# Stack of graph convolution, masked attention, aggregated MLP and graph attention

A Trainium2 kernel in raw Bass, and a series of changes to it. Each change is traced through the code, then its result is given.

The kernel makes two passes over 32 graphs of 512 nodes with 256 features. `first_pass` computes the graph convolution, stores `pre_bn` and `x_res` to DRAM and accumulates `sum_o` and `sum_sq` for the batch norm; its slots alternate by the parity of the graph. `second_pass` interleaves two streams on the engine that calls it: `a`, an eight-head masked attention for graph g, and `b`, an aggregation with an MLP followed by a four-head graph attention, for graph g - 1. PE fills the PSUM tensors `pair`, `obank` and `bank`, VectorE and ScalarE empty them, GpSimd takes powers and sums, and the sync engine moves data. Ordering between engines is by hand-placed semaphores: `Signal.upto(g, k)` turns a graph and a count within it into a threshold, using the declared number of increments per graph.

## The inputs

The reference program's inputs, by name, type and shape:

~~~text
x: float32 [32, 512, 256]
adj: float32 [32, 512, 512]
L0_gnn_W: float32 [256, 256]
L0_gnn_b: float32 [256]
L0_gnn_bn_weight: float32 [256]
L0_gnn_bn_bias: float32 [256]
L0_gnn_res_weight: float32 []
L1_gnn_Wq: float32 [256, 256]
L1_gnn_Wk: float32 [256, 256]
L1_gnn_Wv: float32 [256, 256]
L1_gnn_Wo: float32 [256, 256]
L1_gnn_bo: float32 [256]
L2_gnn_epsilon: float32 []
L2_gnn_W1: float32 [256, 1024]
L2_gnn_b1: float32 [1024]
L2_gnn_rms_weight: float32 [1024]
L2_gnn_W2: float32 [1024, 256]
L2_gnn_b2: float32 [256]
L3_gnn_W: float32 [256, 256]
L3_gnn_a: float32 [4, 128]
~~~

## The kernel

This version passes the check below. Parts that the changes do not touch are left out, as marked.

~~~python
import concourse.bass as bass
from concourse import mybir
from contextlib import ExitStack
import numpy as np
P = 128
G, N, D = 32, 512, 256
T = N // P
K = D // P
H1, DH1 = 8, 32
HID = 1024
KH = HID // P
H3, DH3 = 4, 64
LN_EPS, BN_EPS, RMS_EPS = 1e-5, 1e-5, 1e-6
MASKED = -1e30
SLOPE = 0.2
ROW_SHIFT = 3 * DH1
A_FILLS = 19
O_FILLS = 1 + H1
B_FILLS = 11
class Signal:
    def __init__(self, sem, per, unit=1):
        self.sem, self.per, self.unit = sem, per * unit, unit
    def upto(self, g, k):
        return self.sem, g.loop * (g.step * self.per) + (g.off * self.per + k * self.unit)
class Graph:
    def __init__(self, loop, off=0, step=1):
        self.loop, self.off, self.step = loop, off, step
    def plus(self, n):
        return Graph(self.loop, self.off + n, self.step)
# ... lines 30 to 33 left out
    def index(self):
        return self.loop * self.step + self.off
    def below(self, n):
        return isinstance(self.loop, int) and self.index() < n
def first(g):
    return g.below(1)
def merged(a, b):
    order = [((i + 0.5) / a, "a", i) for i in range(a)] + [((i + 0.5) / b, "b", i) for i in range(b)]
    return [(s, i) for _, s, i in sorted(order)]
def gnn_stack(nc, x, adjT, w0T, b0, bn_w, bn_b, res_w, wqT, wkT, wvT, woT, bo, eps, w1, b1, rms_w, w2, b2,
              w3, att, out):
    f32, bf16, f32r = mybir.dt.float32, mybir.dt.bfloat16, mybir.dt.float32r
    ALU, ACT, AX = mybir.AluOpType, mybir.ActivationFunctionType, mybir.AxisListType
    ctx = ExitStack()
    with ctx:
        def sb(name, *shape, dt=f32):
            return ctx.enter_context(nc.sbuf_tensor(name, list(shape), dt))
        def signal(name, per=1, unit=1):
            return Signal(ctx.enter_context(nc.semaphore(name)), per, unit)
        pre_bn = nc.dram_tensor("pre_bn", [G, N, D], f32, kind="Internal").ap()
        x_res = nc.dram_tensor("x_res", [G, N, D], f32, kind="Internal").ap()
        def nodes(t, g):
            return t[g.index()].rearrange("(t p) d -> p t d", p=P)
# ... lines 57 to 90 left out
        minus_max = sb("minus_max", P, T, H1)
        shiftT = sb("shiftT", H1, N, dt=f32r)
        pT = sb("pT", P, 2, T, N)
        rden1 = sb("rden1", P, 2, T, 1)
# ... lines 95 to 105 left out
        x3 = sb("x3", P, T, D)
        v3 = sb("v3", P, T * H3, DH3 + 1)
        top = sb("top", H3, 2)
        vcol = sb("vcol", P, 2, T, H3)
        rden3 = sb("rden3", P, 2, T, 1)
        a_xbo = a_x1
        att1, att1T = a_h, a_hT
        d_h, d_hT, att3 = b_h, aggT, b_xb2
        rows_of = lambda t: t[0:H3].rearrange("p a b -> p (a b)").rearrange("p (a b) -> p a b", a=2)
        vT, uT, zz = rows_of(b_h), rows_of(aggT), rows_of(aggT)
        z8 = diag[0:H3].rearrange("p a b -> p (a b)")
        x_out = x3
        parts = pT[:, :, :, :].rearrange("p a (s k) n -> p (a s) k n", k=K)
# ... lines 119 to 121 left out
        def two(t, a, b):
            return t[:, a:b, :].rearrange("p (c a) (b d) -> p c (a b) d", c=2, d=D)
        c_at = pT
        c_x, c_xres = two(hid, 0, 4), two(hid, 4, 8)
        c_o, c_sq = two(hsq, 0, 4), two(hsq, 4, 8)
        c_h, c_hT, c_hs = a_h, a_hT, a_x1
        sum_o, sum_sq, bn_t = b_h, aggT[:, :, :].rearrange("p k (b d) -> p (k b) d", d=D), x3
        pair = [ctx.enter_context(nc.psum_tensor(f"pair{i}", [P, 2, N], f32)) for i in range(2)]
        obank = ctx.enter_context(nc.psum_tensor("obank", [P, N], f32))
        bank = [ctx.enter_context(nc.psum_tensor(f"bank{i}", [P, N], f32)) for i in range(3)]
        n_loads = 18
        weights_in = signal("weights_in", n_loads, 16)
        consts = signal("consts", 11)
        setup = signal("setup", 14)
        eps_done = signal("eps_done", 1)
        c_x_in = [signal(f"c_x_in{i}", 1, 16) for i in range(2)]
        c_at_in = [signal(f"c_at_in{i}", 1, 16) for i in range(2)]
        c_eye = signal("c_eye")
        c_deg_sum = signal("c_deg_sum")
        c_deg_in = signal("c_deg_in", 2)
        c_deg_ok = signal("c_deg_ok")
        c_pow = signal("c_pow")
        c_dis_ok = signal("c_dis_ok")
        c_hT_sum = signal("c_hT_sum")
        c_hT_ok = signal("c_hT_ok")
        c_lin = signal("c_lin")
        c_scaled = signal("c_scaled")
        c_hs_ok = signal("c_hs_ok")
        c_agg = signal("c_agg")
        c_o_ok = signal("c_o_ok")
        c_sq_ok = signal("c_sq_ok")
        c_xres_ok = signal("c_xres_ok")
        c_added = [signal(f"c_added{i}", 2) for i in range(2)]
        c_o_out = [signal(f"c_o_out{i}", 1, 16) for i in range(2)]
        c_xres_out = [signal(f"c_xres_out{i}", 1, 16) for i in range(2)]
        c_sums = signal("c_sums", 2)
        bn_steps = signal("bn_steps", 6)
        bn_pow = signal("bn_pow", 1)
        lns = {s: {n: signal(f"{s}_{n}_ok", 1 + (n == "mv")) for n in ("st", "mv", "ve", "rs", "sh", "h")} for s in "cabd"}
        a_x_in = signal("a_x_in", 2, 16)
        a_at_in = signal("a_at_in", 1, 16)
        a_x1_step = signal("a_x1_step", 3)
        a_xbo_ok = signal("a_xbo_ok")
        a_mask_ok = signal("a_mask_ok")
        a_high_ok = signal("a_high_ok", 2)
        a_qk_in = signal("a_qk_in", 24, 16)
        a_shift_in = signal("a_shift_in", H1, 16)
        a_filled = [signal(f"a_filled{i}", A_FILLS) for i in range(2)]
        a_copied = [signal(f"a_copied{i}", A_FILLS) for i in range(2)]
        o_filled = signal("o_filled", O_FILLS)
        o_copied = signal("o_copied", O_FILLS)
        a_rden = signal("a_rden", H1)
        b_at_in = signal("b_at_in", 1, 16)
        b_edge_ok = signal("b_edge_ok")
        b_eye = signal("b_eye")
        b_xb2_ok = signal("b_xb2_ok")
        b_filled = [signal(f"b_filled{i}", B_FILLS) for i in range(3)]
        b_copied = [signal(f"b_copied{i}", B_FILLS) for i in range(3)]
        b_rrms = signal("b_rrms")
        b_diag = signal("b_diag")
        b_norm = signal("b_norm", KH)
        b_tanh = signal("b_tanh", KH)
        b_act = signal("b_act", KH)
        b_top = signal("b_top", 2)
        b_z8 = signal("b_z8")
        b_zz = signal("b_zz")
        b_uT = signal("b_uT")
        b_low = signal("b_low", H3)
        b_max = signal("b_max", H3)
        b_p3 = signal("b_p3", H3)
        b_rden = signal("b_rden", H3)
        b_out = signal("b_out")
        b_stored = signal("b_stored", 1, 16)
        def a_unit(u):
            return u % 2, u // 2
        def b_unit(u):
            return u % 3, u // 3
        U_HT, U_Q, U_K, U_V, U_NAT, U_ST, U_OT, U_WO = 0, 1, 2, 3, 4, 20, 36, 37
        V_AGG, V_HID, V_MS, V_RB, V_OUT, V_HT, V_V3, V_EI, V_EJ, V_VT, V_HEAD = 0, 2, 10, 11, 12, 14, 16, 18, 19, 20, 21
        def second_pass(eng, a, b):
            order = merged(len(a), len(b))
            for f in a:
                f(Graph(0))
            with eng.Fori(1, G) as g:
                for s, i in order:
                    if s == "a":
                        a[i](Graph(g))
                    else:
                        b[i](Graph(g, -1))
            for f in b:
                f(Graph(G - 1))
        def first_pass(eng, fore, mid, back):
            fore(Graph(0), 0)
            back(Graph(0), 0)
            with eng.Fori(0, G // 2 - 1) as i:
                for o in (1, 2):
                    fore(Graph(i, o, 2), o % 2)
                    mid(Graph(i, o - 1, 2), (o - 1) % 2)
                    back(Graph(i, o, 2), o % 2)
            fore(Graph(G - 1), 1)
            mid(Graph(G - 2), 0)
            back(Graph(G - 1), 1)
            mid(Graph(G - 1), 1)
        block = ctx.enter_context(nc.Block())
        @block.sync
        def _(sp):
            def bcast(v, n):
                return v.rearrange("(a n) -> a n", a=1).broadcast_to([P, n])
            loads = [(w, s[:, :, :]) for w, s in ((w0T, w0_s), (wqT, wq_s), (wkT, wk_s), (wvT, wv_s), (woT, wo_s), (w3, w3_s),
                                               (w1, w1_s), (w2, w2_s))]
            for w, s in loads:
                sp.dma_start(s, w.rearrange("(k p) n -> p k n", p=P)).then_inc(weights_in.sem, 16)
            for v, s in ((b0, b0_s), (bo, bo_s), (b2, b2_s), (bn_w, bnw_s), (bn_b, bnb_s)):
                sp.dma_start(s[:, :], bcast(v, D)).then_inc(weights_in.sem, 16)
            sp.dma_start(resw_s[:, :], bcast(res_w, 1)).then_inc(weights_in.sem, 16)
            sp.dma_start(eps_s[:, :], bcast(eps, 1)).then_inc(weights_in.sem, 16)
            sp.dma_start(b1_s[:, :], b1).then_inc(weights_in.sem, 16)
            sp.dma_start(rms_s[:, :], rms_w).then_inc(weights_in.sem, 16)
            sp.dma_start(att_s[:, :, :].rearrange("p h d -> p (h d)"), bcast(att, H3 * 2 * DH3)).then_inc(weights_in.sem, 16)
            def load(g, par):
                if not g.below(2):
                    sp.wait_ge(*c_agg.upto(g.plus(-1), 0))
                    sp.wait_ge(*c_xres_ok.upto(g.plus(-1), 0))
                sp.dma_start(c_x[:, par], nodes(x, g)).then_inc(c_x_in[par].sem, 16)
                sp.dma_start(c_at[:, par], nodes(adjT, g)).then_inc(c_at_in[par].sem, 16)
            def store_res(g, par):
                sp.wait_ge(*c_xres_ok.upto(g, 1))
                sp.dma_start(nodes(x_res, g), c_xres[:, par]).then_inc(c_xres_out[par].sem, 16)
            def store_o(g, par):
                sp.wait_ge(*c_o_ok.upto(g, 1))
                sp.dma_start(nodes(pre_bn, g), c_o[:, par]).then_inc(c_o_out[par].sem, 16)
            load(Graph(0), 0)
            load(Graph(1), 1)
            store_res(Graph(0), 0)
            with sp.Fori(0, G // 2 - 1) as i:
                for o in (1, 2):
                    store_o(Graph(i, o - 1, 2), (o - 1) % 2)
# ... lines 259 to 278 left out
            def store(g):
                sp.wait_ge(*b_out.upto(g, 1))
                sp.dma_start(nodes(out, g), x_out[:, :, :]).then_inc(b_stored.sem, 16)
# ... lines 282 to 293 left out
            def put_shift(g):
                sp.wait_ge(*o_copied.upto(g, 1))
                for h in range(H1):
                    sp.dma_start(q_parts[ROW_SHIFT:ROW_SHIFT + 1, h, :].bitcast(f32),
                                 shiftT[h:h + 1, :].bitcast(f32)).then_inc(a_shift_in.sem, 16)
            load_a(Graph(0))
            load_b(Graph(0))
# ... lines 301 to 316 left out
        def _(pool):
            nc.gpsimd.memset(ident[:, :], 0.0).then_inc(consts.sem, 1)
            nc.gpsimd.memset(ones[:, :], 1.0).then_inc(consts.sem, 1)
            nc.gpsimd.memset(minus_half[:, :], -0.5).then_inc(consts.sem, 1)
# ... lines 321 to 328 left out
            nc.gpsimd.affine_select(out=sel3[:, :, :], in_=sel3[:, :, :], compare_op=ALU.not_equal, fill=1.0, base=0,
                                    pattern=[[-1, H3], [0, P]], channel_multiplier=1).then_inc(consts.sem, 1)
            nc.gpsimd.affine_select(out=ident[:, :], in_=ident[:, :], compare_op=ALU.not_equal, fill=1.0, base=0,
                                    pattern=[[-1, P]], channel_multiplier=1).then_inc(consts.sem, 1)
            pool.wait_ge(consts.sem, 11)
            def power(out_ap, in_ap, n):
                return nc.gpsimd.tensor_tensor(out_ap, in_ap, minus_half[:, 0:n], ALU.pow)
            def rstd(s, g):
                pool.wait_ge(*lns[s]["ve"].upto(g, 1))
                power(ln[s]["rs"][:, :, 0], ln[s]["ve"][:, :, 0], T).then_inc(lns[s]["rs"].sem, 1)
            def fore(g, par):
                pool.wait_ge(*c_deg_ok.upto(g, 1))
                power(c_deg[:, 3, :], c_deg[:, 1, :], T).then_inc(c_pow.sem, 1)
                rstd("c", g)
            def mid(g, par):
                pool.wait_ge(*c_o_ok.upto(g, 1))
                if not first(g):
                    pool.wait_ge(*c_added[1 - par].upto(g.half(), 2 * par))
                nc.gpsimd.tensor_tensor(sum_o[:, :, :], sum_o[:, :, :], c_o[:, par], ALU.add).then_inc(c_added[par].sem, 1)
                pool.wait_ge(*c_sq_ok.upto(g, 1))
                nc.gpsimd.tensor_tensor(sum_sq[:, :, :], sum_sq[:, :, :], c_sq[:, par], ALU.add).then_inc(c_added[par].sem, 1)
# ... lines 350 to 352 left out
            def a_ln(g):
                rstd("a", g)
                pool.wait_ge(*lns["a"]["h"].upto(g, 1))
                nc.gpsimd.tensor_tensor(a_xbo[:, :, :], a_x1[:, :, :], bo_s[:, None, :].broadcast_to([P, T, D]),
                                        ALU.add).then_inc(a_xbo_ok.sem, 1)
# ... lines 358 to 370 left out
        def _(act):
            def normalise(s, g, dst, src, wait=None):
                act.wait_ge(*lns[s]["sh"].upto(g, 1))
                for t in range(T):
                    i = nc.scalar.activation(dst[:, t, :], src[:, t, :], ACT.Relu, bias=ln[s]["sh"][:, t, :],
                                             scale=ln[s]["rs"][:, t, :])
                i.then_inc(lns[s]["h"].sem, 1)
            def fore(g, par):
                if not first(g):
                    act.wait_ge(*c_xres_ok.upto(g, 0))
                normalise("c", g, c_h, c_x[:, par, :, :])
                act.wait_ge(*c_hT_sum.upto(g, 1))
                nc.scalar.activation(c_hT[:, :, :], pair[0][:, :, :], ACT.Copy).then_inc(c_hT_ok.sem, 1)
            def mid(g, par):
                act.wait_ge(*c_agg.upto(g, 1))
                if not g.below(2):
                    act.wait_ge(*c_o_out[par].upto(g.half(), 0))
                    act.wait_ge(*c_added[par].upto(g.half(), 0))
                for t in range(T):
                    src = (obank if t < 2 else bank[2])[:, (t % 2) * D:(t % 2 + 1) * D]
                    i = nc.scalar.activation(c_o[:, par, t, :], src, ACT.Copy, scale=c_dis[:, par, t:t + 1])
                i.then_inc(c_o_ok.sem, 1)
                act.wait_ge(*c_o_ok.upto(g, 1))
                nc.scalar.activation(c_sq[:, par], c_o[:, par], ACT.Square).then_inc(c_sq_ok.sem, 1)
            def back(g, par):
                act.wait_ge(*c_lin.upto(g, 1))
                act.wait_ge(*c_dis_ok.upto(g, 1))
                for t in range(T):
                    i = nc.scalar.activation(c_hs[:, t, :], pair[1][:, t // 2, (t % 2) * D:(t % 2 + 1) * D], ACT.Copy,
                                             scale=c_dis[:, par, t:t + 1])
                i.then_inc(c_scaled.sem, 1)
# ... lines 402 to 415 left out
            def a_shift(g):
                act.wait_ge(*o_filled.upto(g, 1))
                nc.scalar.activation(shiftT[:, :], obank[0:H1, :], ACT.Copy).then_inc(o_copied.sem, 1)
            def a_exp(h):
                def f(g):
                    if h or not first(g):
                        act.wait_ge(*o_filled.upto(g, h))
                    for q in range(2):
                        a_take(g, U_ST + 2 * h + q, pT[:, h % 2, 2 * q:2 * q + 2, :], ACT.Exp, scale=DH1 ** -0.5)
                return f
            def b_take(g, u, dst, func=ACT.Copy, src=None, **more):
                p, n = b_unit(u)
                act.wait_ge(*b_filled[p].upto(g, n + 1))
                nc.scalar.activation(dst, bank[p][:, :] if src is None else src, func, **more).then_inc(b_copied[p].sem, 1)
            def b_hid(i):
                def f(g):
                    for t in (2 * i, 2 * i + 1):
                        p, n = b_unit(V_HID + t)
                        act.wait_ge(*b_filled[p].upto(g, n + 1))
                        nc.scalar.activation(hid[:, t, :], bank[p][:, :], ACT.Identity, bias=b1_s[:, t:t + 1])
                        nc.scalar.activation(hsq[:, t, :], bank[p][:, :], ACT.Square,
                                             bias=b1_s[:, t:t + 1]).then_inc(b_copied[p].sem, 1)
# ... lines 438 to 455 left out
                def f(g):
                    p, n = b_unit(V_HEAD + 3 * h + 1)
                    act.wait_ge(*b_filled[p].upto(g, n + 1))
                    act.wait_ge(*b_copied[V_VT % 3].upto(g, V_VT // 3 + 1))
                    if h >= 2:
                        act.wait_ge(*b_max.upto(g, h - 1))
                    for k in range(T):
                        i = nc.scalar.activation(low[:, h % 2, k, :], bank[p][:, :], ACT.Copy, scale=vcol[:, 1, k, h:h + 1])
                    i.then_inc(b_copied[p].sem, 1)
# ... lines 465 to 475 left out
        def _(dve):
            dve.wait_ge(weights_in.sem, n_loads * 16)
            dve.wait_ge(consts.sem, 11)
            nc.vector.tensor_copy(ident16[:, :], ident[:, :]).then_inc(setup.sem, 1)
            nc.vector.tensor_scalar(eps_ident[:, :], ident[:, :], eps_s[:, 0:1], None, ALU.mult).then_inc(setup.sem, 1)
            nc.vector.tensor_scalar(half_rms[:, :], rms_s[:, :], 0.5, None, ALU.mult).then_inc(setup.sem, 1)
            dve.wait_ge(setup.sem, 3)
# ... lines 483 to 494 left out
            def stats(s, g, src):
                for t in range(T):
                    i = nc.vector.bn_stats(out=ln[s]["st"][:, t, :], in_=src[:, t, :])
                i.then_inc(lns[s]["st"].sem, 1)
                dve.wait_ge(*lns[s]["st"].upto(g, 1))
                st, mv, q4 = ln[s]["st"], ln[s]["mv"], ln[s]["rs"]
                nc.vector.tensor_tensor(mv[:, :, 0], st[:, :, 1], st[:, :, 4], ALU.add)
                nc.vector.scalar_tensor_tensor(out=mv[:, :, 1], in0=st[:, :, 2], scalar=D * LN_EPS, in1=st[:, :, 5],
                                               op0=ALU.add, op1=ALU.add)
                nc.vector.tensor_tensor(ln[s]["sh"][:, :, 0], st[:, :, 1], st[:, :, 4],
                                        ALU.subtract).then_inc(lns[s]["mv"].sem, 1)
                dve.wait_ge(*lns[s]["mv"].upto(g, 1))
                nc.vector.scalar_tensor_tensor(out=q4[:, :, 0], in0=ln[s]["sh"][:, :, 0], scalar=0.25,
                                               in1=ln[s]["sh"][:, :, 0], op0=ALU.mult,
                                               op1=ALU.mult).then_inc(lns[s]["mv"].sem, 1)
                dve.wait_ge(*lns[s]["mv"].upto(g, 2))
                nc.vector.scalar_tensor_tensor(out=ln[s]["ve"][:, :, 0], in0=mv[:, :, 1], scalar=1.0 / D,
                                               in1=q4[:, :, 0], op0=ALU.mult, op1=ALU.add).then_inc(lns[s]["ve"].sem, 1)
            def shift(s, g):
                dve.wait_ge(*lns[s]["rs"].upto(g, 1))
                nc.vector.scalar_tensor_tensor(out=ln[s]["sh"][:, :, 0], in0=ln[s]["mv"][:, :, 0], scalar=-0.5,
                                               in1=ln[s]["rs"][:, :, 0], op0=ALU.mult,
                                               op1=ALU.mult).then_inc(lns[s]["sh"].sem, 1)
            def fore(g, par):
                dve.wait_ge(*c_at_in[par].upto(g.half(), 1))
                for t in range(T):
                    d = c_at[:, par, t, t * P:(t + 1) * P]
                    i = nc.vector.tensor_tensor(d, d, ident[:, :], ALU.add)
                i.then_inc(c_eye.sem, 1)
                dve.wait_ge(*c_x_in[par].upto(g.half(), 1))
                stats("c", g, c_x[:, par, :, :])
                dve.wait_ge(*c_deg_sum.upto(g, 1))
                nc.vector.tensor_scalar(c_deg[:, 0, :], bank[0][:, 0:T], 0.0, None, ALU.is_equal).then_inc(c_deg_in.sem, 1)
                dve.wait_ge(*c_deg_in.upto(g, 1))
                nc.vector.tensor_scalar(c_deg[:, 2, :], c_deg[:, 0, :], -1.0, 1.0, ALU.mult, ALU.add).then_inc(c_deg_in.sem, 1)
                nc.vector.tensor_tensor(c_deg[:, 1, :], bank[0][:, 0:T], c_deg[:, 0, :], ALU.add).then_inc(c_deg_ok.sem, 1)
                shift("c", g)
                dve.wait_ge(*c_pow.upto(g, 1))
                dve.wait_ge(*c_deg_in.upto(g, 2))
                nc.vector.tensor_tensor(c_dis[:, par, :], c_deg[:, 3, :], c_deg[:, 2, :], ALU.mult).then_inc(c_dis_ok.sem, 1)
                dve.wait_ge(*lns["c"]["h"].upto(g, 1))
                if not g.below(2):
                    dve.wait_ge(*c_xres_out[par].upto(g.half(), 0))
                nc.vector.scalar_tensor_tensor(out=c_xres[:, par], in0=c_h[:, :, :], scalar=resw_s[:, 0:1],
                                               in1=c_x[:, par], op0=ALU.mult, op1=ALU.add).then_inc(c_xres_ok.sem, 1)
            def back(g, par):
                dve.wait_ge(*c_scaled.upto(g, 1))
                dve.wait_ge(*c_dis_ok.upto(g, 1))
                for t in range(T):
                    i = nc.vector.scalar_tensor_tensor(out=c_hs[:, t, :], in0=b0_s[:, :], scalar=c_dis[:, par, t:t + 1],
                                                       in1=c_hs[:, t, :], op0=ALU.mult, op1=ALU.add)
                i.then_inc(c_hs_ok.sem, 1)
# ... lines 547 to 565 left out
            def a_ln(g):
                wide = [P, T, D]
                dve.wait_ge(*a_x_in.upto(g, 2))
                if not first(g):
                    dve.wait_ge(*lns["a"]["h"].upto(g, 0))
                    dve.wait_ge(*a_xbo_ok.upto(g, 0))
                nc.vector.tensor_tensor(a_o[:, :, :], a_o[:, :, :], bn_scale[:, None, :].broadcast_to(wide),
# ... lines 573 to 591 left out
            def a_max(h):
                def f(g):
                    for q in range(2):
                        p, n = a_unit(U_NAT + 2 * h + q)
                        dve.wait_ge(*a_filled[p].upto(g, n + 1))
                        nc.vector.tensor_reduce(minus_max[:, 2 * q:2 * q + 2, h], pair[p][:, :, :], AX.X, ALU.max,
                                                negate=True).then_inc(a_copied[p].sem, 1)
                return f
            def a_head(h):
                def f(g):
                    dve.wait_ge(*o_filled.upto(g, 2 + h))
                    o = obank[:, 0:T * (DH1 + 1)].rearrange("p (t d) -> p t d", d=DH1 + 1)
                    nc.vector.reciprocal(rden1[:, h % 2], o[:, :, DH1:DH1 + 1]).then_inc(a_rden.sem, 1)
                    dve.wait_ge(*a_rden.upto(g, h + 1))
                    nc.vector.tensor_tensor(att1[:, :, h * DH1:(h + 1) * DH1], o[:, :, 0:DH1],
                                            rden1[:, h % 2].broadcast_to([P, T, DH1]), ALU.mult).then_inc(o_copied.sem, 1)
                return f
            def a_wo(g):
# ... lines 610 to 612 left out
                if not first(g):
                    dve.wait_ge(*lns["b"]["h"].upto(g, 0))
                    dve.wait_ge(*b_xb2_ok.upto(g, 0))
                nc.vector.tensor_tensor(x_mid[:, :, :], pair[p][:, :, :].rearrange("p a (b d) -> p (a b) d", d=D),
# ... lines 617 to 638 left out
            def b_silu(g):
# ... lines 640 to 643 left out
                for t in range(KH):
                    dve.wait_ge(*b_tanh.upto(g, t + 1))
                    i = nc.vector.scalar_tensor_tensor(out=hid[:, t, :], in0=hsq[:, t, :], scalar=1.0, in1=hid[:, t, :],
                                                       op0=ALU.add, op1=ALU.mult)
                    i.then_inc(b_act.sem, 1) if t < KH - 1 else i.then_inc(b_copied[p].sem, 1)
            def b_x3(g):
                dve.wait_ge(*b_xb2_ok.upto(g, 1))
# ... lines 651 to 663 left out
            def b_factors(g):
                pi, ni = b_unit(V_EI)
                pj, nj = b_unit(V_EJ)
                dve.wait_ge(*b_filled[pj].upto(g, nj + 1))
                nc.vector.tensor_reduce(top[:, 0:1], bank[pj][0:H3, :], AX.X, ALU.max, negate=True).then_inc(b_top.sem, 1)
                dve.wait_ge(*b_top.upto(g, 1))
                nc.vector.tensor_scalar(top[:, 1:2], top[:, 0:1], SLOPE, None, ALU.mult).then_inc(b_top.sem, 1)
# ... lines 671 to 675 left out
            def b_vcol(g):
                p, n = b_unit(V_VT)
                dve.wait_ge(*b_filled[p].upto(g, n + 1))
                nc.vector.tensor_copy(vcol[:, :, :, :].rearrange("p s t h -> p (s t h)"),
                                      bank[p][:, 0:2 * T * H3]).then_inc(b_copied[p].sem, 1)
            def b_prob(h):
                def f(g):
                    p, n = b_unit(V_HEAD + 3 * h)
                    pl, nl = b_unit(V_HEAD + 3 * h + 1)
                    dve.wait_ge(*b_filled[p].upto(g, n + 1))
                    dve.wait_ge(*b_copied[pl].upto(g, nl + 1))
                    dve.wait_ge(*b_copied[V_VT % 3].upto(g, V_VT // 3 + 1))
                    for k in range(T):
                        i = nc.vector.scalar_tensor_tensor(out=low[:, h % 2, k, :], in0=bank[p][:, :],
                                                           scalar=vcol[:, 0, k, h:h + 1], in1=low[:, h % 2, k, :],
                                                           op0=ALU.mult, op1=ALU.max)
                        if k == T - 1:
                            i.then_inc(b_copied[p].sem, 1)
                    dve.wait_ge(*b_copied[p].upto(g, n + 1))
                    if h >= 2:
                        po, no = b_unit(V_HEAD + 3 * (h - 2) + 2)
                        dve.wait_ge(*b_filled[po].upto(g, no + 1))
                    nc.vector.tensor_tensor(p3T[:, h % 2], low[:, h % 2], edge[:, :, :], ALU.mult).then_inc(b_max.sem, 1)
                return f
            def b_head(h):
                def f(g):
                    p, n = b_unit(V_HEAD + 3 * h + 2)
                    dve.wait_ge(*b_filled[p].upto(g, n + 1))
                    o = bank[p][:, 0:T * (DH3 + 1)].rearrange("p (t d) -> p t d", d=DH3 + 1)
                    nc.vector.reciprocal(rden3[:, h % 2], o[:, :, DH3:DH3 + 1]).then_inc(b_rden.sem, 1)
                    dve.wait_ge(*b_rden.upto(g, h + 1))
                    nc.vector.tensor_tensor(att3[:, :, h * DH3:(h + 1) * DH3], o[:, :, 0:DH3],
                                            rden3[:, h % 2].broadcast_to([P, T, DH3]), ALU.mult).then_inc(b_copied[p].sem, 1)
# ... lines 709 to 713 left out
            def both(*fs):
                return lambda g: [f(g) for f in fs]
# ... lines 716 to 721 left out
        def _(pe):
            pe.wait_ge(weights_in.sem, n_loads * 16)
            pe.wait_ge(setup.sem, 11)
            def flip(dst, src, k):
                for t in range(T):
                    i = nc.tensor.transpose(dst[:, t * P:(t + 1) * P], src[:, t, k * P:(k + 1) * P], ident[:, :])
                return i
            def fore(g, par):
                pe.wait_ge(*c_eye.upto(g, 1))
                if not first(g):
                    pe.wait_ge(*c_deg_ok.upto(g, 0))
                for t in range(T):
                    for k in range(T):
                        i = nc.tensor.matmul(bank[0][:, t:t + 1], c_at[:, par, k, t * P:(t + 1) * P], ones[:, 0:1],
                                             start=k == 0, stop=k == T - 1)
                i.then_inc(c_deg_sum.sem, 1)
                pe.wait_ge(*lns["c"]["h"].upto(g, 1))
                if not first(g):
                    pe.wait_ge(*c_hT_ok.upto(g, 0))
                for k in range(K):
                    i = flip(pair[0][:, k, :], c_h, k)
                i.then_inc(c_hT_sum.sem, 1)
            def mid(g, par):
                pe.wait_ge(*c_hs_ok.upto(g, 1))
                if not first(g):
                    pe.wait_ge(*c_o_ok.upto(g, 0))
                for t in range(T):
                    dst = (obank if t < 2 else bank[2])[:, (t % 2) * D:(t % 2 + 1) * D]
                    for k in range(T):
                        i = nc.tensor.matmul(dst, c_at[:, par, k, t * P:(t + 1) * P], c_hs[:, k, :],
                                             start=k == 0, stop=k == T - 1)
                i.then_inc(c_agg.sem, 1)
            def back(g, par):
                pe.wait_ge(*c_hT_ok.upto(g, 1))
                if not first(g):
                    pe.wait_ge(*c_scaled.upto(g, 0))
                for t in range(T):
                    for k in range(K):
                        i = nc.tensor.matmul(pair[1][:, t // 2, (t % 2) * D:(t % 2 + 1) * D],
                                             c_hT[:, k, t * P:(t + 1) * P], w0_s[:, k, :], start=k == 0, stop=k == K - 1)
                i.then_inc(c_lin.sem, 1)
# ... lines 763 to 766 left out
            for n, s in enumerate((sum_o, sum_sq)):
                for t in range(T):
                    i = nc.tensor.matmul(obank[:, n * D:(n + 1) * D], ones[:, :], s[:, t, :], start=t == 0, stop=t == T - 1)
                i.then_inc(c_sums.sem, 1)
            pe.wait_ge(bn_steps.sem, 7)
            def a_free(g, u):
                p, n = a_unit(u)
                if n or not first(g):
                    pe.wait_ge(*a_copied[p].upto(g, n))
                return pair[p], a_filled[p].sem
# ... lines 777 to 786 left out
                def f(g):
                    for s, k in ready:
                        pe.wait_ge(*s.upto(g, k))
                    dst, full = a_free(g, u)
                    for k in range(K):
                        i = flip(dst[:, k, :], src, k)
                    i.then_inc(full, 1)
                return f
            def rows(dst, hT, w):
                for t in range(T):
                    for k in range(K):
                        i = nc.tensor.matmul(dst[:, t // 2, (t % 2) * D:(t % 2 + 1) * D], hT[:, k, t * P:(t + 1) * P],
                                             w[:, k, :], start=k == 0, stop=k == K - 1)
                return i
            def a_qkv(g):
                pe.wait_ge(*a_copied[0].upto(g, 1))
                for u, w in ((U_Q, wq_s), (U_K, wk_s)):
                    dst, full = a_free(g, u)
                    for j in range(K):
                        for k in range(K):
                            i = nc.tensor.matmul(dst[:, j, :], w[:, k, j * P:(j + 1) * P], a_hT[:, k, :],
                                                 start=k == 0, stop=k == K - 1)
                    i.then_inc(full, 1)
                dst, full = a_free(g, U_V)
                rows(dst, a_hT, wv_s).then_inc(full, 1)
            def a_nat(h):
                def f(g):
                    pe.wait_ge(*a_qk_in.upto(g, 24))
                    for q in range(2):
                        dst, full = a_free(g, U_NAT + 2 * h + q)
                        for b in range(2):
                            t = 2 * q + b
                            i = nc.tensor.matmul(dst[:, b, :], q_parts[0:ROW_SHIFT, h, t * P:(t + 1) * P],
                                                 k_parts[0:ROW_SHIFT, h, :], start=True, stop=True)
                        i.then_inc(full, 1)
                return f
            def a_shift(g):
                for p in range(2):
                    pe.wait_ge(*a_copied[p].upto(g, U_ST // 2))
                dst, full = o_free(g, 0)
                for t in range(T):
                    i = nc.tensor.transpose(dst[0:H1, t * P:(t + 1) * P], minus_max[:, t, :], ident[:, :])
                i.then_inc(full, 1)
            def a_scores(h):
                def f(g):
                    pe.wait_ge(*a_shift_in.upto(g, H1))
                    pe.wait_ge(*a_mask_ok.upto(g, 1))
                    for q in range(2):
                        dst, full = a_free(g, U_ST + 2 * h + q)
                        for b in range(2):
                            k = 2 * q + b
                            nc.tensor.matmul(dst[:, b, :], ident16[:, :], maskT[:, k, :], start=True, stop=False)
                            i = nc.tensor.matmul(dst[:, b, :], k_parts[0:ROW_SHIFT + 1, h, k * P:(k + 1) * P],
                                                 q_parts[0:ROW_SHIFT + 1, h, :], start=False, stop=True)
                        i.then_inc(full, 1)
                return f
            def a_values(h):
                def f(g):
                    for p in range(2):
                        pe.wait_ge(*a_copied[p].upto(g, U_ST // 2 + h + 1))
                    dst, full = o_free(g, 1 + h)
                    for t in range(T):
                        for k in range(T):
                            i = nc.tensor.matmul(dst[:, t * (DH1 + 1):(t + 1) * (DH1 + 1)], pT[:, h % 2, k, t * P:(t + 1) * P],
                                                 v1[:, k * H1 + h, :], start=k == 0, stop=k == T - 1)
                    i.then_inc(full, 1)
                return f
            def a_wo(g):
                pe.wait_ge(*a_copied[0].upto(g, A_FILLS))
                dst, full = a_free(g, U_WO)
                rows(dst, att1T, wo_s).then_inc(full, 1)
            def b_agg(g):
                pe.wait_ge(*lns["b"]["h"].upto(g, 1))
                pe.wait_ge(*b_eye.upto(g, 1))
                for j in range(K):
                    dst, full = b_free(g, V_AGG + j)
                    for k in range(T):
                        i = nc.tensor.matmul(dst[:, :], b_h[:, k, j * P:(j + 1) * P], b_at[:, k, :],
                                             start=k == 0, stop=k == T - 1)
                    i.then_inc(full, 1)
            def b_hid(n):
                def f(g):
                    for j in range(K):
                        pe.wait_ge(*b_copied[j].upto(g, 1))
                    for t in (2 * n, 2 * n + 1):
                        dst, full = b_free(g, V_HID + t)
                        for k in range(K):
                            i = nc.tensor.matmul(dst[:, :], w1_s[:, k, t * P:(t + 1) * P], aggT[:, k, :],
                                                 start=k == 0, stop=k == K - 1)
                        i.then_inc(full, 1)
                return f
            def b_ms(g):
# ... lines 879 to 882 left out
                for t in range(T):
                    for k in range(KH):
                        i = nc.tensor.matmul(dst[:, t:t + 1], hsq[:, k, t * P:(t + 1) * P], ones[:, 0:1],
                                             start=k == 0, stop=k == KH - 1)
                i.then_inc(full, 1)
            def b_rb(g):
                pe.wait_ge(*b_diag.upto(g, 1))
                dst, full = b_free(g, V_RB)
                nc.tensor.matmul(dst[:, :], ones[:, :], diag[:, :, :].rearrange("p t n -> p (t n)"),
                                 start=True, stop=True).then_inc(full, 1)
            def b_out2(g):
                p, n = b_unit(V_RB)
                pe.wait_ge(*b_copied[p].upto(g, n + 1))
                for q in range(2):
                    dst, full = b_free(g, V_OUT + q)
                    for t in (2 * q, 2 * q + 1):
                        for k in range(KH):
                            i = nc.tensor.matmul(dst[:, (t % 2) * D:(t % 2 + 1) * D], hid[:, k, t * P:(t + 1) * P],
                                                 w2_s[:, k, :], start=k == 0, stop=k == KH - 1)
                    i.then_inc(full, 1)
            def d_flip(g):
                pe.wait_ge(*lns["d"]["h"].upto(g, 1))
                for k in range(K):
                    dst, full = b_free(g, V_HT + k)
                    flip(dst, d_h, k).then_inc(full, 1)
            def b_v3(g):
                for j in range(K):
                    p, n = b_unit(V_HT + j)
                    pe.wait_ge(*b_copied[p].upto(g, n + 1))
                for q in range(2):
                    dst, full = b_free(g, V_V3 + q)
                    for t in (2 * q, 2 * q + 1):
                        for k in range(K):
                            i = nc.tensor.matmul(dst[:, (t % 2) * D:(t % 2 + 1) * D], d_hT[:, k, t * P:(t + 1) * P],
                                                 w3_s[:, k, :], start=k == 0, stop=k == K - 1)
                    i.then_inc(full, 1)
                for s, u in enumerate((V_EI, V_EJ)):
                    dst, full = b_free(g, u)
                    for k in range(K):
                        i = nc.tensor.matmul(dst[0:H3, :], att_w[:, s, k, :], d_hT[:, k, :], start=k == 0, stop=k == K - 1)
                    i.then_inc(full, 1)
            def b_vt(g):
                p, n = b_unit(V_EJ)
                pe.wait_ge(*b_copied[p].upto(g, n + 1))
                dst, full = b_free(g, V_VT)
                for s in range(2):
                    for t in range(T):
                        c = (s * T + t) * H3
                        i = nc.tensor.matmul(dst[:, c:c + H3], vT[:, s, t * P:(t + 1) * P], ident[0:H3, 0:H3], start=True, stop=True)
                i.then_inc(full, 1)
            def b_spread(h):
                def f(g):
                    pe.wait_ge(*b_uT.upto(g, 1))
                    for s in range(2):
                        dst, full = b_free(g, V_HEAD + 3 * h + s)
                        nc.tensor.matmul(dst[:, :], sel3[:, h, :], uT[:, s, :], start=True, stop=True).then_inc(full, 1)
                return f
            def b_values(h):
                def f(g):
                    pe.wait_ge(*b_max.upto(g, h + 1))
                    dst, full = b_free(g, V_HEAD + 3 * h + 2)
                    w = DH3 + 1
                    for t in range(T):
                        for k in range(T):
                            i = nc.tensor.matmul(dst[:, t * w:(t + 1) * w], p3T[:, h % 2, k, t * P:(t + 1) * P],
                                                 v3[:, k * H3 + h, :], start=k == 0, stop=k == T - 1)
                    i.then_inc(full, 1)
                return f
            def both(*fs):
                return lambda g: [f(g) for f in fs]
            none = lambda g: None
            a = [none, a_flip(a_h, U_HT, [(lns["a"]["h"], 1)]), a_qkv] + [a_nat(h) for h in range(H1)] + [a_shift] \
                + [a_scores(0)] + [both(a_scores(h), a_values(h - 1)) for h in range(1, H1)] \
                + [both(a_values(H1 - 1), a_flip(att1, U_OT, [(o_copied, O_FILLS)])), a_wo]
            b = [none, b_agg] + [b_hid(n) for n in range(4)] + [b_ms, b_rb, none, b_out2, none, d_flip, b_v3, none, b_vt] \
                + [b_spread(0)] + [both(b_spread(h), b_values(h - 1)) for h in range(1, H3)] + [b_values(H3 - 1)]
            second_pass(pe, a, b)
def kernel(**inputs):
    import concourse.bacc as _bacc
    from concourse.bass_utils import run_bass_kernel_spmd as _run
    i = inputs
    t2 = lambda w: w.T
    laid = {
        "x": i["x"], "adjT": i["adj"].transpose(0, 2, 1), "w0T": t2(i["L0_gnn_W"]), "b0": i["L0_gnn_b"],
        "bn_w": i["L0_gnn_bn_weight"], "bn_b": i["L0_gnn_bn_bias"], "res_w": i["L0_gnn_res_weight"].reshape(1),
# ... lines 968 to 974 left out
    aps = [nc.dram_tensor(n, a.shape, mybir.dt.from_np(a.dtype), kind="ExternalInput").ap() for n, a in arrays.items()]
    aps.append(nc.dram_tensor("out_0", (G, N, D), mybir.dt.float32, kind="ExternalOutput").ap())
# ... lines 977 to 979 left out
~~~

## The check

Each version is built for the chip and then run in the instruction-level simulator with its race detector on. The run must end, and the outputs must be finite and agree with the reference within bounds. A version can fail by a data race (a PSUM bank conflict among them), a semaphore race, a deadlock, NaN or inf, wrong values, a read of memory that it has not written, or a refusal by the build. The simulator fills memory that was never written with NaN and refuses most reads of bytes that still belong to an earlier tile.

## Change 1, to the kernel above

~~~diff
--- before.py
+++ after.py
@@ -829,7 +829,7 @@
                 i.then_inc(full, 1)
             def a_scores(h):
                 def f(g):
-                    pe.wait_ge(*a_shift_in.upto(g, H1))
+                    pe.wait_ge(*a_shift_in.upto(g, 1))
                     pe.wait_ge(*a_mask_ok.upto(g, 1))
                     for q in range(2):
                         dst, full = a_free(g, U_ST + 2 * h + q)
@@ -928,7 +928,7 @@
                 for s in range(2):
                     for t in range(T):
                         c = (s * T + t) * H3
-                        i = nc.tensor.matmul(dst[:, c:c + H3], vT[:, s, t * P:(t + 1) * P], ident[0:H3, 0:H3], start=True, stop=True)
+                        i = nc.tensor.transpose(dst[:, c:c + H3], vT[:, s, t * P:(t + 1) * P], ident[0:H3, 0:H3])
                 i.then_inc(full, 1)
             def b_spread(h):
                 def f(g):
~~~

The change makes `a_scores` wait for a count of 1 instead of `H1` on `a_shift_in`, and makes `b_vt` use `nc.tensor.transpose` instead of a matmul against `ident`. Two things are to be checked: whether row `ROW_SHIFT` of `q_parts` has landed for head `h` before `a_scores(h)` reads it, and whether each transpose leaves in `dst` the block of `vT` that `b_vcol` copies.

`put_shift` issues eight copies, one per head, from `shiftT[h:h + 1, :]` into row `ROW_SHIFT` of `q_parts`, each adding 16 to `a_shift_in`; a graph adds 128. Nothing waits between the eight, so all can be in flight together. `a_scores(h)` reads `q_parts[0:ROW_SHIFT + 1, h, :]`, which includes that row. Its threshold for graph 0 is now 16, for every h.

The Trainium skill's page "DMA: Bandwidth & Descriptors" says that a copy runs on up to 16 DMA engines that finish independently, and that copies sharing one semaphore can fill each other's count. A value of 16 can come from any of the eight, or from parts of several, so it does not say that head 0's row has landed. For heads 1 to 7 the count of 16 covers no more. Of the remaining waits, the one on `a_mask_ok` is for `maskT`, and `a_free`'s on `a_copied` follow no shift copy. The wait is a semaphore race, first met in `a_scores(0)` of `Graph(0)`.

In `b_vt`, the skill's page "TensorE: Matmul & The Clock Gate" gives a transpose as `in.T @ identity`, the product the old matmul formed, and the 32 columns that `b_vcol` copies are the same.

Verdict: it fails with a semaphore race.

Result: the version failed with a semaphore race.

~~~text
SemaphoreRace: PE (I-2105) waits for semaphore $163 a_shift_in >= 16, which can be met by SP (I-177) (incremented it to 16) and also by SP (I-180) (incremented it to 64): on hardware the wait may pass after either.
~~~

## Change 2, to the kernel above

This one passes the check and is taken as given; a later change starts from it.

~~~diff
--- before.py
+++ after.py
@@ -199,15 +199,17 @@
         U_HT, U_Q, U_K, U_V, U_NAT, U_ST, U_OT, U_WO = 0, 1, 2, 3, 4, 20, 36, 37
         V_AGG, V_HID, V_MS, V_RB, V_OUT, V_HT, V_V3, V_EI, V_EJ, V_VT, V_HEAD = 0, 2, 10, 11, 12, 14, 16, 18, 19, 20, 21
         def second_pass(eng, a, b):
-            order = merged(len(a), len(b))
+            def both_streams(g, before):
+                for s, i in merged(len(a), len(b)):
+                    if s == "a":
+                        a[i](g)
+                    else:
+                        b[i](before)
             for f in a:
                 f(Graph(0))
-            with eng.Fori(1, G) as g:
-                for s, i in order:
-                    if s == "a":
-                        a[i](Graph(g))
-                    else:
-                        b[i](Graph(g, -1))
+            both_streams(Graph(1), Graph(0))
+            with eng.Fori(2, G) as g:
+                both_streams(Graph(g), Graph(g, -1))
             for f in b:
                 f(Graph(G - 1))
         def first_pass(eng, fore, mid, back):
~~~

## Change 3, on top of change 2

~~~diff
--- before.py
+++ after.py
@@ -215,7 +215,11 @@
         def first_pass(eng, fore, mid, back):
             fore(Graph(0), 0)
             back(Graph(0), 0)
-            with eng.Fori(0, G // 2 - 1) as i:
+            for o in (1, 2):
+                fore(Graph(o), o % 2)
+                mid(Graph(o - 1), (o - 1) % 2)
+                back(Graph(o), o % 2)
+            with eng.Fori(1, G // 2 - 1) as i:
                 for o in (1, 2):
                     fore(Graph(i, o, 2), o % 2)
                     mid(Graph(i, o - 1, 2), (o - 1) % 2)
~~~

The change takes the first iteration of the `first_pass` loop out as straight code on integer graphs, and starts that loop at 1. Two things are to be checked: whether the waits that `first(g)` and `g.below(2)` omit in `mid` and `fore`, such as those on `c_added` and `c_xres_out`, protect nothing for these graphs, and whether `g.half()` gives `Graph(1)` and `Graph(2)` the thresholds their parity's semaphores require.

The straight code gives `mid` the integers 0 and 1 and `fore` 1 and 2. For `Graph(0)`, PE's `mid` skips `c_o_ok` and GpSimd's skips `c_added[1 - par]`; no earlier graph has filled `obank` and `bank[2]` or added into `sum_o`. For graphs 0 and 1, ScalarE's `mid` skips `c_o_out[par]` and `c_added[par]`, and for graph 1 VectorE's `fore` skips `c_xres_out[1]`. `c_o`, `c_sq` and `c_xres` have two slots chosen by `par`, so these graphs are each slot's first writers. `Graph(2)` fails `below(2)`, so its `fore` keeps the wait on `c_xres_out[0]`; its `mid` runs in the loop at i = 1 with every wait.

A parity's semaphore advances once every two graphs. The calls already present fix `half` on integers: `fore(Graph(G - 1), 1)` needs 16 × 16 = 256 on `c_at_in[1]`, so index 31 gives 15, as 30 does and as 0 gives 0. That halving sends 1 to 0 and 2 to 1: `c_at_in[1]` ≥ 16, `c_at_in[0]` ≥ 32, `c_xres_out[0]` ≥ 16. The 14 trips left run `fore` on 3 to 30 and `mid` on 2 to 29, so every graph still runs once.

Verdict: it passes the check.

Result: the version passed the check.

## Change 4, to the kernel above

~~~diff
--- before.py
+++ after.py
@@ -213,7 +213,11 @@
         def first_pass(eng, fore, mid, back):
             fore(Graph(0), 0)
             back(Graph(0), 0)
-            with eng.Fori(0, G // 2 - 1) as i:
+            for o in (1, 2):
+                fore(Graph(o), o % 2)
+                mid(Graph(o - 1), (o - 1) % 2)
+                back(Graph(o), o % 2)
+            with eng.Fori(1, G // 2 - 1) as i:
                 for o in (1, 2):
                     fore(Graph(i, o, 2), o % 2)
                     mid(Graph(i, o - 1, 2), (o - 1) % 2)
~~~

The change writes out the first iteration of the `first_pass` loop with `Graph(0)`, `Graph(1)` and `Graph(2)`, and runs the loop from 1. Two things are to be checked: whether `g.half()` on these integer graphs yields the `c_at_in`, `c_x_in` and `c_added` thresholds of the right graph, and whether no buffer reuse depends on a wait that `first(g)` or `g.below(2)` leaves out there.

`c_at_in` and `c_x_in` are pairs chosen by `par`, and each member gains 16 per graph of its parity. The kernel already takes `half` of integers: `fore(Graph(G - 1), 1)` must reach 256 on `c_at_in[1]`, the sixteenth load, so 31 halves to 15; `Graph(G - 2)` halves to 15 and `Graph(0)` to 0. By the same halving `Graph(1)` becomes 0 and `Graph(2)` becomes 1. `fore` then waits for 16 on the odd pair and 32 on the even one, the first odd load and the second even load. In `mid(Graph(1), 1)` GpSimd waits for `c_added[0]` at 0 × 2 + 2 = 2, both adds of graph 0.

`Graph(1)` is not `first`, so `c_h` is still guarded by `c_xres_ok` ≥ 1, `pair[0]` by `c_hT_ok` ≥ 1 and `pair[1]` by `c_scaled` ≥ 1. `below(2)` removes `c_o_out[par]` and `c_added[par]` for graphs 0 and 1, and `c_xres_out[1]` for graph 1, all with k = 0 and a halved index of 0: thresholds of 0 on slots nobody has used. `first` removes `c_o_ok` and `c_added[1]` at 0 for graph 0. Slot 0 of `c_xres` is reused by `Graph(2)`, which waits for 16 on `c_xres_out[0]`.

Verdict: it passes the check.

Result: the version passed the check.
